# A change to a kernel

A Trainium2 kernel in raw Bass. Each change is traced through the code before it is run; then its result is given, and at the end why.

## The inputs

From the reference program:

~~~python
kernel_name = 'mk_perceiver_d1_seqx_r4_5a2f39'
~~~

The reference program's inputs, by name, type and shape:

~~~text
x: float32 [2, 256, 512]
ctx_2048: float32 [2, 4096, 512]
itok_BxS_0_1023: int32 [2, 256]
L0_xattn_W_kvc: float32 [512, 128]
L0_xattn_W_dq: float32 [512, 192]
L0_xattn_W_uq: float32 [192, 2048]
L0_xattn_W_qr: float32 [192, 1024]
L0_xattn_W_uk: float32 [128, 2048]
L0_xattn_W_kr: float32 [128, 64]
L0_xattn_W_uv: float32 [128, 2048]
L0_xattn_W_o: float32 [2048, 512]
L0_attn_Wq: float32 [512, 1024]
L0_attn_Wk: float32 [512, 512]
L0_attn_Wv: float32 [512, 512]
L0_attn_Wo: float32 [1024, 512]
L0_ffn_w_gate: float32 [1408, 512]
L0_ffn_w_up: float32 [1408, 512]
L0_ffn_w_down: float32 [512, 1408]
L0_ffn_up_reorder_index: int32 [512]
L0_ffn_down_reorder_index: int32 [1408]
~~~

## The kernel

This version passes the check below. Parts that the changes do not touch are left out, as marked.

~~~python
from contextlib import ExitStack
import numpy as np
import concourse.bass as bass
from concourse import mybir
F32 = mybir.dt.float32
BF16 = mybir.dt.bfloat16
I32 = mybir.dt.int32
U32 = mybir.dt.uint32
ALU = mybir.AluOpType
ACT = mybir.ActivationFunctionType
AX = mybir.AxisListType
P = 128
B, S, D = 2, 256, 512
LK = 4096
NT = B * S // P
TPB = S // P
DC = D // P
H, HD, KVC, QC, R = 16, 128, 128, 192, 64
QLO, QHI = P, QC - P
LOOKBACK = 8
WIN = LOOKBACK + 1
GQ = P // H
NG = P // GQ
GK = WIN * GQ
GN = 96
XSCALE = 1.0 / float(np.sqrt(np.float32(HD + R)))
NEG = -1e30
NH, NKV, AD = 16, 8, 64
# ... lines 29 to 33 left out
NB = FI // P
# ... lines 35 to 42 left out
HG = 4
WARM = 2
NP = H // 2
NHG = H // HG
PW = 3 * P
# ... lines 48 to 67 left out
class Own:
    def __init__(self, sem):
        self.sem, self.n = sem, 0
    def inc(self, ins):
        self.n += 1
        ins.then_inc(self.sem, 1)
# ... lines 74 to 96 left out
class Arena:
    def __init__(self, nc, at):
        self.nc, self.at = nc, at
    def put(self, name, shape, dt=F32):
        size = int(np.prod(shape[1:])) * (2 if dt == BF16 else 4)
        t = self.nc.alloc_sbuf_tensor_at(name, shape, dt, offset=self.at)
        self.at += (size + 31) // 32 * 32
        return t
def build(nc, a, out):
    with ExitStack() as es:
        T, A, V, G, SP = nc.tensor, nc.scalar, nc.vector, nc.gpsimd, nc.sync
        def sem(name):
            return es.enter_context(nc.semaphore(name))
# ... lines 110 to 113 left out
        m = Arena(nc, (nc.sbuf_base + 31) // 32 * 32)
        ident, identb = m.put("ident", [P, P]), m.put("identb", [P, P], BF16)
        x1, tab = m.put("x1", [P, NT * D]), m.put("tab", [P, NT * P])
        half, st, st_s = m.put("half", [P, 1]), m.put("st", [P, 12]), m.put("st_s", [P, 12])
        hN, hT = m.put("hN", [P, D]), m.put("hT", [P, D])
        segi, useg_i = m.put("segi", [P, NT], I32), m.put("useg_i", [NT * GQ, NG], I32)
        seg, beg, bstart, qrow = (m.put(n, [P, NT]) for n in ("seg", "beg", "bstart", "qrow"))
        idxc, idxq, di = m.put("idxc", [P, NT], I32), m.put("idxq", [P, NT], I32), m.put("di", [P, NB], I32)
        wsc = m.put("wsc", [P, 2 * NB + D // P])
        wst = [m.put(f"wst{i}", [P, 6]) for i in range(3)]
        tri = m.put("tri", [P, P])
        at_rows = m.at
        cg, wkj = m.put("cg", [P, WIN * D]), m.put("wkj", [P, WIN * 2 * R])
# ... lines 127 to 135 left out
        gq, uq_hi = m.put("gq", [P, NP * PW]), m.put("uq_hi", [P, NP * P])
        at_vo = m.at
        vo = m.put("vo", [P, H * D])
        at_small = m.at
        wqr_hi, qtab = m.put("wqr_hi", [P, NP // 2 * P]), m.put("qtab", [P, NT * P])
        wdq, wkvc, wkr = m.put("wdq", [P, DC * 2 * P]), m.put("wkvc", [P, DC * KVC]), m.put("wkr", [P, 2 * R])
        pat, mtmp = m.put("pat", [NT * GQ, 2 * GK]), m.put("mtmp", [NT * GQ, 4 * GK])
        useg = m.put("useg", [NT * GQ, NG])
# ... lines 144 to 149 left out
        at_pr = m.at
# ... lines 151 to 153 left out
        oc = m.put("oc", [P, P * H])
# ... lines 155 to 160 left out
        m.at = at_kr + 4 * HG * D
        at_qa = m.at
        qa, qr = (m.put(n, [P, P * H]) for n in ("qa", "qr"))
        wqr_lo, tabT, tabX = m.put("wqr_lo", [P, H * R]), m.put("tabT", [P, NT * P]), m.put("tabX", [P, NT * P])
        eg, msk = m.put("eg", [P, NT * P], BF16), m.put("msk", [P, NG * GN], BF16)
        assert m.at <= nc.sbuf_usable_end
        uq_lo = Arena(nc, at_tiles).put("uq_lo", [P, H * HD])
        uk, uv = Arena(nc, at_pt).put("uk", [KVC, H * HD]), Arena(nc, at_oc).put("uv", [KVC, H * HD])
        m = Arena(nc, at_qa)
        wo = [m.put(f"wo{g}", [HD, HG * D]) for g in range(2)]
# ... lines 171 to 177 stand in the diff
        wk, wv = m.put("wk", [P, DC * NKV * AD]), m.put("wv", [P, DC * NKV * AD])
        qwu, qwd = m.put("qwu", [P, DC * FI], BF16), m.put("qwd", [P, NB * D], BF16)
        xf, xm, xq, xqT = m.put("xf", [P, D]), m.put("xm", [P, D], BF16), m.put("xq", [P, D], BF16), m.put("xqT", [P, D], BF16)
        assert m.at <= at_fold
        m = Arena(nc, at_fold)
        wq = m.put("wq", [P, DC * NH * AD])
        assert m.at <= at_vo
        m = Arena(nc, at_vo)
        wao = m.put("wao", [P, 8 * D])
# ... lines 187 to 189 left out
        m = Arena(nc, at_small)
# ... lines 191 to 195 left out
        m = Arena(nc, at_tiles)
# ... lines 197 to 200 left out
        m = Arena(nc, at_scores)
# ... lines 202 to 205 left out
        g, t = [m.put(f"g{i}", [P, FW]) for i in range(2)] + [g2, g3], m.put("t", [P, FI])
        ty = m.put("ty", [P, THALF[0][1] * P])
        rden = [m.put(f"rden{i}", [P, 2 * REP]) for i in range(2)]
        assert m.at <= nc.sbuf_usable_end
        qrows = nc.dram_tensor("q_rows", (NB, P, 2 * D), BF16).ap()
        qdown = nc.dram_tensor("q_down", (DC, P, FI), BF16).ap()
        scales = nc.dram_tensor("q_scales", (2 * NB + D // P, P), F32).ap()
# ... lines 213 to 219 stand in the diff
        s_var, s_rstd, s_hN = sem("s_var"), sem("s_rstd"), sem("s_hN")
        s_var_s, s_rstd_s, s_hN_s = sem("s_var_s"), sem("s_rstd_s"), sem("s_hN_s")
        s_var_f, s_rstd_f, s_xscale = sem("s_var_f"), sem("s_rstd_f"), sem("s_xscale")
        s_idx, s_eg, s_zero, s_msk = sem("s_idx"), sem("s_eg"), sem("s_zero"), sem("s_msk")
# ... lines 224 to 237 left out
        def by_hq(buf, h0, n, step=1):
            return buf.rearrange("p (g h q) -> p h g q", h=H, q=GQ)[:, h0:h0 + (n - 1) * step + 1:step]
# ... lines 240 to 243 left out
        def wq_hi(j):
            return wqr_hi[j % 2 * QHI:(j % 2 + 1) * QHI, j // 2 * P:(j // 2 + 1) * P]
        def gq_hi(h):
            return gq[h % 2 * QHI:(h % 2 + 1) * QHI, h // 2 * PW + 2 * P:(h // 2 + 1) * PW]
        def matmuls(parts):
            for o, terms in parts:
                for n, (l, rh) in enumerate(terms):
                    ins = T.matmul(o, l, rh, start=n == 0, stop=n == len(terms) - 1)
            return ins
# ... lines 253 to 261 stand in the diff
            ps = take(("uk", j))
            if 2 * j % HG == 0:
                T.wait_ge(ld_w[g]["uk"], 16)
            for i in range(2):
                ins = T.transpose(ps.t[:, i * P:(i + 1) * P], uk[:, (2 * j + i) * HD:(2 * j + i + 1) * HD], ident[:])
            ins.then_inc(ps.done[0], 1)
        def pe_query_fold(j):
# ... lines 269 to 271 left out
            T.wait_ge(*at["uk", j].read)
            for i in range(2):
                T.matmul(ps.t[:, i * P:(i + 1) * P], t[:, i * P:(i + 1) * P], t[:, PW + i * P:PW + (i + 1) * P], start=True, stop=True)
            for i in range(2):
                ins = T.matmul(ps.t[i * QHI:(i + 1) * QHI, 2 * P:PW], t[:, 2 * P + i * QHI:2 * P + (i + 1) * QHI],
                               t[:, PW + i * P:PW + (i + 1) * P], start=True, stop=True, tile_position=(0, i * QHI))
            ins.then_inc(ps.done[0], 1)
        def pe_value_transposes(g):
            ps = take(("uv", g))
            T.wait_ge(ld_w[g]["uv"], 16)
            for i in range(HG):
                h = g * HG + i
                ins = T.transpose(ps.t[:, i * P:(i + 1) * P], uv[:, h * HD:(h + 1) * HD], ident[:])
            ins.then_inc(ps.done[0], 1)
        def pe_output_fold(g):
            T.wait_ge(*at["uv", g].read)
            T.wait_ge(ld_w[g]["wo"], 16)
            for i in range(HG):
                ps = take(("vo", g * HG + i))
                T.matmul(ps.t[:], uvT[g % 2][:, i * HD:(i + 1) * HD], wo[g][:, i * D:(i + 1) * D],
                         start=True, stop=True).then_inc(ps.done[0], 1)
        def pe_h_transpose(key, made, no):
            ps = take(key)
            T.wait_ge(made, no + 1)
            for k in range(DC):
                ins = T.transpose(ps.t[:, k * P:(k + 1) * P], hN[:, k * P:(k + 1) * P], ident[:])
            ins.then_inc(ps.done[0], 1)
        def pe_window_transposes(ti, s):
            for jj in range(3):
                ps = take(("wt", ti, 3 * s + jj))
                for k in range(DC):
                    o = (3 * s + jj) * D + k * P
                    ins = T.transpose(ps.t[:, k * P:(k + 1) * P], cg[:, o:o + P], ident[:])
                ins.then_inc(ps.done[0], 1)
        def pe_key_latents(ti, s):
# ... lines 307 to 310 left out
            matmuls([(ps.t[:, 0:3 * P], [(wkvc[:, k * KVC:(k + 1) * KVC], cb[:, k * 3 * P:(k + 1) * 3 * P])
                                         for k in range(DC)])]).then_inc(ps.done[0], 1)
        def pe_output_projection(ti, turn):
            po = take(("xo", ti), obank)
            if ti == 0:
                T.wait_ge(*at["vo", H - 2].read)
                T.wait_ge(*at["vo", H - 1].read)
            for n in range(4):
                T.wait_ge(*at["oc", ti, n].read)
            for h in range(H):
                if turn and h == H // 2:
                    pe_turn(turned(ti + 1, 4))
                ins = T.matmul(po.t[:], oc[:, h * P:(h + 1) * P], vo[:, h * D:(h + 1) * D], start=h == 0, stop=h == H - 1)
            ins.then_inc(po.done[0], 1)
        def pe_turn(pieces):
            for p in pieces:
                T.wait_ge(s_wout, p + 1)
                T.wait_ge(s_identb, 1)
                for n, (o, blocks) in enumerate(halves(p)):
                    ps = take(("wq", p, n))
# ... lines 331 to 334 left out
        def pe_queries(ti, key, bank, lo, hi, first):
# ... lines 336 to 339 left out
            for i in range(4):
                for n in range(2):
                    ins = T.matmul(ps[n].t[:, i * P:(i + 1) * P], hi(first + 2 * i + n), qc[n * QHI:(n + 1) * QHI, P:2 * P],
                                   start=False, stop=i == 3, tile_position=(n * QHI, 0))
                    if i == 3:
                        ins.then_inc(ps[n].done[0], 1)
        def pe_cross(ti):
            T.wait_ge(ld["cg"], 16 * (ti + 1))
            pe_window_transposes(ti, 0)
            for s in range(3):
# ... lines 350 to 352 left out
                    pe_h_transpose(("hT", ti), s_hN, ti)
                if ti == 0 and s == 0:
                    T.wait_ge(ld["wkvc"], 16)
                pe_key_latents(ti, s)
# ... lines 357 to 364 stand in the diff
                ps = take("tabT")
                for k in range(NT):
                    ins = T.transpose(ps.t[:, k * P:(k + 1) * P], qtab[:, k * P:(k + 1) * P], ident[:])
                ins.then_inc(ps.done[0], 1)
            pq = take(("qc", ti))
            T.wait_ge(*at["hT", ti].read)
            if ti == 0:
                T.wait_ge(ld["wdq"], 32)
            matmuls([(pq.t[:, n * P:(n + 1) * P], [(wdq[:, (2 * k + n) * P:(2 * k + n + 1) * P], hT[:, k * P:(k + 1) * P])
# ... lines 374 to 377 left out
            for s in range(3):
                ps = take(("kr", ti, s))
                T.wait_ge(*at["kl", ti, s].read)
                kv = kc[:, 0:NG * GK].rearrange("p (g j q) -> p j g q", g=NG, j=WIN)
                matmuls([(ps.t[:, jj * P:(jj + 1) * P], [(wkj[:, (3 * s + jj) * P:(3 * s + jj + 1) * P], kv[:, 3 * s + jj])])
                         for jj in range(3)]).then_inc(ps.done[0], 1)
            if ti == 0:
                T.wait_ge(ld["wqr"], 48)
                T.wait_ge(*at["g", NP - 1].read)
# ... lines 387 to 391 left out
            for n in range(4):
                ps = take(("kn", ti, n))
                for i in range(4):
                    g = 4 * n + i
                    ins = T.transpose(ps.t[0:GK, i * P:(i + 1) * P], kc[:, g * GK:(g + 1) * GK], ident[:])
# ... lines 397 to 436 left out
        def pe_weights_transposed(ti, n):
            ps = take(("pT", ti, n))
            T.wait_ge(s_prob, 4 * ti + n + 1)
            for i in range(4):
                ins = T.transpose(ps.t[0:GK, i * P:(i + 1) * P], pr[n][:, i * GK:(i + 1) * GK], ident[:])
            ins.then_inc(ps.done[0], 1)
        def pe_project_queries(i, n):
            ps = take(("sq", i, n))
            if i == 0 and n == 0:
                T.wait_ge(ld["wq"], 16)
            matmuls([(ps.t[:], [(hT[:, k * P:(k + 1) * P], wq[:, k * 1024 + n * 512:k * 1024 + (n + 1) * 512])
                                for k in range(DC)])]).then_inc(ps.done[0], 1)
        def pe_project_keys(i):
            ps = take(("sk", i))
            T.wait_ge(*at["shT", i].read)
            if i == 0:
                T.wait_ge(ld["wk"], 16)
            matmuls([(ps.t[:], [(hT[:, k * P:(k + 1) * P], wk[:, k * 512:(k + 1) * 512]) for k in range(DC)])]).then_inc(ps.done[0], 1)
        def pe_project_values(i):
            ps = take(("sv", i))
            if i == 0:
                T.wait_ge(ld["wv"], 16)
            matmuls([(ps.t[:], [(hT[:, k * P:(k + 1) * P], wv[:, k * 512:(k + 1) * 512]) for k in range(DC)])]).then_inc(ps.done[0], 1)
        def pe_project_transposes(i):
            for n in range(2):
                ps = take(("skT", i, n))
                T.wait_ge(s_sn, 3 * i + 1)
                for j in range(4):
                    ins = T.transpose(ps.t[:, j * P:(j + 1) * P], kn2[:, (4 * n + j) * P:(4 * n + j + 1) * P], ident[:])
                ins.then_inc(ps.done[0], 1)
            for n in range(2):
                ps = take(("sqT", i, n))
                T.wait_ge(s_sn, 3 * i + n + 2)
                for j in range(4):
                    ins = T.transpose(ps.t[:, j * P:(j + 1) * P], sn[:, (4 * n + j) * P:(4 * n + j + 1) * P], ident[:])
# ... lines 472 to 476 left out
        def pe_scores(i, u):
# ... lines 478 to 483 left out
            for n, (kh, kt) in enumerate(unit_blocks(i, u)):
                for r in range(REP):
                    h = slice(r * AD, (r + 1) * AD)
# ... lines 487 to 490 left out
        def pe_values(i, u):
# ... lines 492 to 498 left out
            for pair in range(khs[0] // 2, khs[-1] // 2 + 1):
                y = take(("y", i, pair))
                matmuls([(y.t[:, (2 * j + r) * VW:(2 * j + r + 1) * VW],
                          [(x[:, r * 512 + n * P:r * 512 + (n + 1) * P], v1[kt][:, kh * VW:(kh + 1) * VW])
                           for n, (kh, kt) in enumerate(blocks) if kh == 2 * pair + j])
                         for j in range(2) for r in range(REP)]).then_inc(y.done[0], 1)
        def pe_attention_transposes(i):
            for n in range(2):
                ps = take(("yT", i, n))
                T.wait_ge(*at["y", i, 3].read)
                for j in range(4):
                    ins = T.transpose(ps.t[:, j * P:(j + 1) * P], yn[:, (4 * n + j) * P:(4 * n + j + 1) * P], ident[:])
                ins.then_inc(ps.done[0], 1)
        def pe_attention_out(i):
            ps = take(("so", i))
            if i == 0:
                T.wait_ge(ld["wao"], 16)
            for n in range(2):
                T.wait_ge(*at["yT", i, n].read)
            matmuls([(ps.t[:], [(yT[:, k * P:(k + 1) * P], wao[:, k * D:(k + 1) * D]) for k in range(8)])]).then_inc(ps.done[0], 1)
# ... lines 519 to 536 left out
        def pe_t_transposes(i):
            for n, (o, blocks) in enumerate(THALF):
# ... lines 539 to 556 left out
        def tensor_program():
            pe_warm()
            T.wait_ge(ld["ident"], 16)
            pe_query_transposes(0)
            for j in range(NP):
                if j + 1 < NP:
# ... lines 563 to 569 stand in the diff
            pe_project_queries(0, 0)
            pe_project_queries(0, 1)
            pe_project_values(0)
            pe_h_transpose(("shT", 1), s_hN_s, 1)
            pe_turn(turned(NT, 0))
# ... lines 575 to 642 left out
        def copy_out(dst, ps, src):
            A.wait_ge(*ps.done)
            A.activation(dst, src, ACT.Copy).then_inc(ps.read[0], 1)
        def act_query_fold(j):
            if j >= 2:
# ... lines 648 to 657 stand in the diff
            for m in range(9):
                if on_act("wt", m):
                    cb = ct[(3 * ti + m // 3) % 2]
                    if 3 * ti + m // 3 >= 2:
                        c0 = 3 * ti + m // 3 - 2
                        A.wait_ge(*at["kl", c0 // 3, c0 % 3].done)
                    ps = at["wt", ti, m]
                    copy_out(cb[:].rearrange("p (k j q) -> p k j q", k=DC, j=3)[:, :, m % 3, :], ps,
                             ps.t[:].rearrange("p (k q) -> p k q", k=DC))
                if m == 4:
                    act_turned(turned(ti, 0))
                if m % 3 == 2 and m > 2:
# ... lines 670 to 676 stand in the diff
            pq = at["qc", ti]
            A.wait_ge(*pq.done)
            A.activation(qc[:], pq.t[:, 0:2 * P], ACT.Copy).then_inc(pq.read[0], 1)
            if ti == 0:
                A.wait_ge(s_zero, 2)
            for s in range(3):
                ps = at["kr", ti, s]
                copy_out(kr[:, 0:NG * GK].rearrange("p (g j q) -> p j g q", g=NG, j=WIN)[:, 3 * s:3 * s + 3], ps,
# ... lines 685 to 687 left out
            for n in range(4):
                ps = at["qa", ti, n]
                copy_out(by_hq(qa[:], 8 * (n // 2) + n % 2, 4, 2), ps, ps.t[:].rearrange("p (h g q) -> p h g q", h=4, q=GQ))
# ... lines 691 to 715 left out
        def act_quant(pieces):
            for p in pieces:
# ... lines 718 to 720 left out
                for k in range(segs):
                    act.inc(A.activation(w[:, k * n:(k + 1) * n], w[:, k * n:(k + 1) * n], ACT.Copy, scale=s[:, 4 + k:5 + k]))
# ... lines 723 to 726 left out
        def act_turned(pieces):
            for p in pieces:
                last = at["wq", p, len(halves(p)) - 1]
                A.wait_ge(*last.done)
                for n, (o, blocks) in enumerate(halves(p)):
                    ps = at["wq", p, n]
# ... lines 733 to 777 left out
        def act_t_magnitude(i):
# ... lines 779 to 781 left out
            for o, blocks in THALF:
                e = slice(o * P, (o + blocks) * P)
                A.activation(tm[:, e], t[:, e], ACT.Abs, scale=ts[i % 2][:, 4:5]).then_inc(s_tmag, 1)
        def act_t_transposed(i):
            if i:
                A.wait_ge(*ot_at["pd", i - 1].done)
# ... lines 788 to 805 stand in the diff
            act_project_values(0)
            act_turned(turned(NT, 0))
            act_h_transposed(1)
            act_project_transposes(0)
# ... lines 810 to 856 left out
        def dve_layer_norm(xin, st, hN, var, rstd, made, no):
            dve.inc(V.bn_stats(st[:, 0:6], xin))
            V.wait_ge(dve.sem, dve.n)
            dve.inc(V.bn_aggr(st[:, 6:8], st[:, 0:6]))
            V.wait_ge(dve.sem, dve.n)
            V.tensor_scalar(st[:, 8:9], st[:, 7:8], EPS, None, ALU.add).then_inc(var, 1)
            V.wait_ge(rstd, no + 1)
            V.tensor_scalar(hN[:], xin, st[:, 6:7], st[:, 9:10], ALU.subtract, ALU.mult).then_inc(made, 1)
        def dve_rope(ps, heads, cs, sn_, ra_, rb_, signal):
# ... lines 866 to 870 left out
            V.tensor_tensor(av, xv, cs.unsqueeze(1).to_broadcast([P, heads, AD]), ALU.mult).then_inc(signal, 1)
            V.tensor_tensor(bv[:, :, 0:hf], xv[:, :, hf:2 * hf], sn_[:, 0:hf].unsqueeze(1).to_broadcast([P, heads, hf]),
                            ALU.mult).then_inc(signal, 1)
            V.tensor_tensor(bv[:, :, hf:2 * hf], xv[:, :, 0:hf], sn_[:, hf:2 * hf].unsqueeze(1).to_broadcast([P, heads, hf]),
                            ALU.mult).then_inc(ps.read[0], 1)
        def dve_output_projection(ti):
            xin, po = x1[:, ti * D:(ti + 1) * D], ot_at["xo", ti]
            V.wait_ge(*po.done)
            V.tensor_tensor(xin, po.t[:], xin, ALU.add).then_inc(po.read[0], 1)
        def dve_indices():
            V.wait_ge(ld["segi"], 16)
            V.wait_ge(ld["bstart"], 16)
            dve.inc(V.tensor_copy(seg[:], segi[:]))
            V.wait_ge(dve.sem, dve.n)
            dve.inc(V.tensor_scalar(beg[:], seg[:], -float(LOOKBACK), 0.0, ALU.add, ALU.max))
            V.wait_ge(dve.sem, dve.n)
            dve.inc(V.tensor_scalar(beg[:], beg[:], float(LK - WIN), None, ALU.min))
            V.wait_ge(dve.sem, dve.n)
            V.tensor_tensor(idxc[:], beg[:], bstart[:], ALU.add).then_inc(s_idx, 1)
            V.wait_ge(ld["qrow"], 16)
            V.tensor_tensor(idxq[:], qrow[:], beg[:], ALU.subtract).then_inc(s_idx, 1)
        def dve_selection():
            V.wait_ge(ld["ident"], 16)
            V.wait_ge(s_zero, 1)
            V.tensor_copy(eg[0:NT * GQ, :].rearrange("p (t h q) -> p t h q", t=NT, h=H),
                          ident[0:NT * GQ, 0:NT * GQ].rearrange("p (t q) -> p t q", t=NT).unsqueeze(2).to_broadcast([NT * GQ, NT, H, GQ])).then_inc(s_eg, 1)
        def dve_masks():
            V.wait_ge(ld["pat"], 16)
            V.wait_ge(ld["useg"], 16 * NT)
            dve.inc(V.tensor_scalar(useg[:], useg_i[:], -float(LOOKBACK), 0.0, ALU.add, ALU.max))
            V.wait_ge(dve.sem, dve.n)
            dve.inc(V.tensor_scalar(useg[:], useg[:], float(LK - WIN), None, ALU.min))
            V.wait_ge(dve.sem, dve.n)
            dve.inc(V.tensor_tensor(useg[:], useg_i[:], useg[:], ALU.subtract))
            V.wait_ge(dve.sem, dve.n)
            shape = [NT * GQ, 4, GK]
            for b in range(4):
                tv = mtmp[:].rearrange("p (g k) -> p g k", k=GK)
                dve.inc(V.tensor_tensor(tv, pat[:, GK:].unsqueeze(1).to_broadcast(shape),
                                        useg[:, 4 * b:4 * (b + 1)].unsqueeze(2).to_broadcast(shape), ALU.subtract))
                V.wait_ge(dve.sem, dve.n)
                dve.inc(V.scalar_tensor_tensor(mtmp[:], mtmp[:], float(LOOKBACK), mtmp[:], ALU.add, ALU.mult))
                V.wait_ge(dve.sem, dve.n)
                dve.inc(V.tensor_scalar(mtmp[:], mtmp[:], 0.0, NEG, ALU.is_gt, ALU.mult))
                V.wait_ge(dve.sem, dve.n)
                ins = V.tensor_tensor(msk[0:NT * GQ, 4 * b * GN:4 * (b + 1) * GN].rearrange("p (g k) -> p g k", k=GN)[:, :, 0:GK], tv,
                                      pat[:, 0:GK].unsqueeze(1).to_broadcast(shape), ALU.add)
                if b < 3:
                    dve.inc(ins)
                else:
                    ins.then_inc(s_msk, 1)
                V.wait_ge(dve.sem, dve.n)
# ... lines 923 to 936 stand in the diff
            ins.then_inc(s_wkj, 1)
        def dve_tables():
            V.wait_ge(*at["tabT"].read)
            for c in range(2):
                dve.inc(V.tensor_copy(tabX[c * R:(c + 1) * R, :], tabT[(1 - c) * R:(2 - c) * R, :]))
            V.wait_ge(dve.sem, dve.n)
        def dve_rotary_queries(ti, n):
            ps = at["qr", ti, n]
            V.wait_ge(*ps.done)
            for c in range(2):
                rows = slice(c * R, (c + 1) * R)
                src = ps.t[rows, :].rearrange("p (h g q) -> p h g q", h=4, q=GQ)
                for o, tb in enumerate((tabT, tabX) if c == 0 else (tabX, tabT)):
                    tv = tb[rows, ti * P:(ti + 1) * P].rearrange("p (g q) -> p g q", q=GQ).unsqueeze(1).to_broadcast([R, 4, NG, GQ])
                    ins = V.tensor_tensor(by_hq(qr[o * R:(o + 1) * R, :], 2 * n + c, 4, 4), src, tv, ALU.mult)
            ins.then_inc(ps.read[0], 1)
        def dve_output_fold(g):
            for h in range(g * HG + 1, (g + 1) * HG, 2):
                copy_in(vo[:, h * D:(h + 1) * D], at["vo", h], at["vo", h].t[:])
        def dve_cross(ti):
            for s in range(4):
                if s == 1:
# ... lines 959 to 966 stand in the diff
                        if not on_act("wt", m):
                            c0 = 3 * ti + s - 2
                            if c0 >= 0:
                                V.wait_ge(*at["kl", c0 // 3, c0 % 3].done)
# ... lines 971 to 973 left out
                if s:
                    ps = at["kl", ti, s - 1]
                    if ti:
                        V.wait_ge(*at["kn", ti - 1, 3].done)
                    copy_in(kc[:, 0:NG * GK].rearrange("p (g j q) -> p j g q", g=NG, j=WIN)[:, 3 * s - 3:3 * s], ps,
# ... lines 979 to 985 stand in the diff
            else:
                V.wait_ge(*at["sc", ti - 1, 3].done)
            if ti == 0:
                dve_tables()
# ... lines 990 to 995 left out
            for n in range(4):
# ... lines 997 to 1002 left out
                dve.inc(V.tensor_reduce(s[:, 0:4], sv, AX.X, ALU.max))
                V.wait_ge(dve.sem, dve.n)
                V.tensor_tensor(pv, sv, s[:, 0:4].unsqueeze(2).to_broadcast([P, 4, GK]), ALU.subtract).then_inc(ps.read[0], 1)
                dve_quant(ti, 6 + n)
                V.wait_ge(s_exp, 4 * ti + n + 1)
                dve.inc(V.tensor_reduce(s[:, 4:8], pv, AX.X, ALU.add))
# ... lines 1009 to 1013 left out
            for n in range(4):
# ... lines 1015 to 1017 left out
                copy_in(oc[:].rearrange("p (h g q) -> p g h q", h=H, q=GQ)[:, 4 * n:4 * (n + 1)], ps,
                        ps.t[:].rearrange("p (g h q) -> p g h q", h=H, q=GQ))
        def dve_piece_top(p):
# ... lines 1021 to 1029 left out
            dve.inc(V.tensor_reduce(s[:, 0:segs], sv, AX.X, ALU.max, apply_absolute_value=True))
            V.wait_ge(dve.sem, dve.n)
            dve.inc(V.reciprocal(s[:, 2:2 + segs], s[:, 0:segs]))
# ... lines 1033 to 1035 left out
        def dve_piece_round(p):
# ... lines 1037 to 1039 left out
            V.scalar_tensor_tensor(w, x, 1.5 * 2.0 ** 14, w, ALU.max, ALU.add).then_inc(s_wadd, 1)
        def dve_piece_out(p):
# ... lines 1042 to 1044 left out
            V.scalar_tensor_tensor(x, x, 1.5 * 2.0 ** 14, w, ALU.max, ALU.subtract).then_inc(s_wout, 1)
# ... lines 1046 to 1055 left out
        def dve_self_norm(i):
# ... lines 1057 to 1060 left out
            dve_layer_norm(x1[:, i * D:(i + 1) * D], st_s, hN, s_var_s, s_rstd_s, s_hN_s, i)
        def dve_self_rope(i, n):
            cos, sin = tab[:, i * P:i * P + AD], tab[:, i * P + AD:i * P + 2 * AD]
# ... lines 1064 to 1072 left out
        def dve_values(i, pair):
# ... lines 1074 to 1078 left out
            dve.inc(V.reciprocal(rd[:], y.t[:, AD:AD + (2 * REP - 1) * VW + 1:VW]))
            V.wait_ge(dve.sem, dve.n)
            V.tensor_tensor(yn[:, pair * 256:(pair + 1) * 256].rearrange("p (h d) -> p h d", d=AD), yv[:, :, 0:AD],
                            rd[:].unsqueeze(2).to_broadcast([P, 2 * REP, AD]), ALU.mult).then_inc(y.read[0], 1)
# ... lines 1083 to 1086 left out
        def dve_attention_add(i):
            ps, xo = at["so", i], x1[:, i * D:(i + 1) * D]
            V.wait_ge(*ps.done)
            V.tensor_tensor(xo, ps.t[:], xo, ALU.add).then_inc(ps.read[0], 1)
        def dve_x_norm(i):
            w, xin = xs[i % 2], x1[:, i * D:(i + 1) * D]
# ... lines 1093 to 1095 left out
            dve.inc(V.bn_stats(st_f[:, 0:6], xin))
            V.wait_ge(dve.sem, dve.n)
            dve.inc(V.bn_aggr(st_f[:, 6:8], st_f[:, 0:6]))
# ... lines 1099 to 1101 left out
            V.tensor_scalar(st_f[:, 8:9], st_f[:, 7:8], EPS, None, ALU.add).then_inc(s_var_f, 1)
            dve.inc(V.tensor_scalar(xf[:], xin, st_f[:, 6:7], None, ALU.subtract))
# ... lines 1104 to 1106 left out
            dve.inc(V.tensor_reduce(w[:, 0:1], xf[:], AX.X, ALU.max, apply_absolute_value=True))
            V.wait_ge(dve.sem, dve.n)
            dve.inc(V.reciprocal(w[:, 1:2], w[:, 0:1]))
            V.wait_ge(dve.sem, dve.n)
            V.tensor_scalar(w[:, 4:5], w[:, 1:2], FP8_MAX * 2.0 ** 20, None, ALU.mult).then_inc(s_xtop, 1)
            dve.inc(V.tensor_scalar(w[:, 2:3], w[:, 1:2], FP8_MAX, None, ALU.mult))
            V.wait_ge(dve.sem, dve.n)
            dve.inc(V.tensor_scalar(xy[:], xf[:], w[:, 2:3], None, ALU.mult))
            V.wait_ge(s_rstd_f, i + 1)
            V.tensor_scalar(w[:, 3:4], w[:, 0:1], st_f[:, 9:10], -1.0 / FP8_MAX, ALU.mult, ALU.mult).then_inc(s_xscale, 1)
        def dve_x_round(i):
            V.wait_ge(s_xmag, i + 1)
            V.wait_ge(s_xscale, i + 1)
            dve.inc(V.scalar_tensor_tensor(xy[:], xm[:], ROUND, xy[:], ALU.max, ALU.add))
# ... lines 1121 to 1123 left out
            V.scalar_tensor_tensor(xq[:], xm[:], ROUND, xy[:], ALU.max, ALU.subtract).then_inc(s_xq, 1)
# ... lines 1125 to 1143 left out
        def dve_gates(i):
            for c in range(NCH):
# ... lines 1146 to 1150 left out
                dve.inc(V.tensor_reduce(tops[:, c:c + 1], t[:, o:o + n], AX.X, ALU.max, apply_absolute_value=True))
        def dve_t_top(i):
# ... lines 1153 to 1157 left out
            dve.inc(V.tensor_reduce(w[:, 0:1], tops[:], AX.X, ALU.max))
            V.wait_ge(dve.sem, dve.n)
            dve.inc(V.reciprocal(w[:, 3:4], w[:, 0:1]))
            V.wait_ge(dve.sem, dve.n)
            V.tensor_scalar(w[:, 4:5], w[:, 3:4], FP8_MAX * 2.0 ** 20, None, ALU.mult).then_inc(s_ttop, 1)
            dve.inc(V.tensor_scalar(w[:, 1:2], w[:, 3:4], FP8_MAX, None, ALU.mult))
            dve.inc(V.tensor_scalar(w[:, 2:3], w[:, 0:1], -1.0 / FP8_MAX, None, ALU.mult))
        def dve_t_round(i):
# ... lines 1166 to 1168 left out
            for n, (o, blocks) in enumerate(THALF):
                e, y = slice(o * P, (o + blocks) * P), ty[:, 0:blocks * P]
# ... lines 1171 to 1173 left out
                dve.inc(V.tensor_scalar(y, t[:, e], w[:, 1:2], None, ALU.mult))
                V.wait_ge(s_tmag, 2 * i + n + 1)
                V.wait_ge(dve.sem, dve.n)
                dve.inc(V.scalar_tensor_tensor(y, tm[:, e], ROUND, y, ALU.max, ALU.add))
                V.wait_ge(dve.sem, dve.n)
                V.scalar_tensor_tensor(tq[:, e], tm[:, e], ROUND, y, ALU.max, ALU.subtract).then_inc(s_tq, 1)
        def dve_finish(i):
            po, xin = ot_at["pd", i], x1[:, i * D:(i + 1) * D]
# ... lines 1182 to 1188 left out
            V.tensor_tensor(ot[:], ot[:], xin, ALU.add).then_inc(s_ot, 1)
        def vector_program():
            V.memset(hN[:], 0.0).then_inc(s_warm, 1)
            V.wait_ge(ld["ident"], 16)
            V.tensor_copy(identb[:], ident[:]).then_inc(s_identb, 1)
            for j in range(NP):
                ps = at["g", j]
                copy_in(gq[:, j * PW:(j + 1) * PW], ps, ps.t[:, 0:PW])
                if j == 1:
                    dve_indices()
# ... lines 1199 to 1204 stand in the diff
            dve_self_rope(0, 1)
            dve_self_rope(0, 2)
            dve_self_norm(1)
            dve_output_projection(NT - 1)
            dve_project_transposes(0)
# ... lines 1210 to 1274 left out
            dve_finish(3)
        def pool_rstd(st, var, rstd, no):
            G.wait_ge(var, no + 1)
            G.tensor_tensor(st[:, 9:10], st[:, 8:9], half[:], ALU.pow).then_inc(rstd, 1)
# ... lines 1279 to 1285 stand in the diff
                                 bass.IndirectOffsetOnAxis(ap=idxc[:, ti:ti + 1], axis=0)).then_inc(ld["cg"], 16)
        def pool_cross(ti):
            pool_rstd(st, s_var, s_rstd, ti)
            if ti == 0:
                G.wait_ge(*at["vo", H - 1].done)
                G.memset(kr[:, NG * GK:], 0.0).then_inc(s_zero, 1)
# ... lines 1292 to 1301 left out
            for n in range(4):
                pv = pr[n][:].rearrange("p (g k) -> p g k", g=4)
                G.wait_ge(s_rec, 4 * ti + n + 1)
                G.tensor_tensor(pv, pv, sm[n][:, 8:12].unsqueeze(2).to_broadcast([P, 4, GK]), ALU.mult).then_inc(s_prob, 1)
            for place in range(6, 11):
                pool_quant(ti, place)
        def pool_rows(p):
            if p >= 3:
                G.wait_ge(s_wout, p - 2)
            else:
                G.wait_ge(ld["di"], 16)
            G.indirect_dma_start(wr[p % 3][:, 0:2 * D], None, a["w_gu"],
                                 bass.IndirectOffsetOnAxis(ap=di[:, p:p + 1], axis=0)).then_inc(ld_wr[p % 3], 16)
# ... lines 1315 to 1318 left out
        def pool_self_rope(i, n):
# ... lines 1320 to 1323 left out
            G.wait_ge(s_srot, 2 * j + 2)
            G.wait_ge(*ps.read)
            if n == 0:
                if i:
                    G.wait_ge(*at["skT", i - 1, 1].done)
                G.tensor_tensor(kn2[:].rearrange("p (h c d) -> p h c d", h=8, c=2), av.unsqueeze(2).to_broadcast([P, 8, 2, AD]),
                                bv.unsqueeze(2).to_broadcast([P, 8, 2, AD]), ALU.add).then_inc(s_sn, 1)
            else:
                if i:
                    G.wait_ge(*at["sqT", i - 1, n - 1].done)
                G.tensor_tensor(sn[:, (n - 1) * 512:n * 512], sa[j % 2][:], sbb[j % 2][:], ALU.add).then_inc(s_sn, 1)
        def pool_mask(i, u):
            no = unit_no(i, u)
            G.wait_ge(s_px, no + 1)
            if no == 0:
                G.wait_ge(ld["tri"], 16)
            if i % TPB:
                x = px[no % 3][:].rearrange("p (h k q) -> p h k q", k=2, q=P)[:, :, 1, :]
                G.tensor_tensor(x, x, tri[:].unsqueeze(1).to_broadcast([P, 4, P]), ALU.mult).then_inc(s_tri, 1)
            else:
                x = px[no % 3][:].rearrange("p (h q) -> p h q", q=P)
                G.tensor_tensor(x, x, tri[:].unsqueeze(1).to_broadcast([P, 8, P]), ALU.mult).then_inc(s_tri, 1)
        def gpsimd_program():
            G.memset(half[:], -0.5)
            G.memset(msk[:], 0.0)
            G.memset(eg[:], 0.0).then_inc(s_zero, 1)
            pool_gather(0)
            for ti in range(NT):
                G.indirect_dma_start(qtab[:, ti * P:(ti + 1) * P], None, a["rtab"],
                                     bass.IndirectOffsetOnAxis(ap=idxq[:, ti:ti + 1], axis=0)).then_inc(ld["qtab"], 16)
            G.memset(kc[:, NG * GK:], 0.0)
            G.wait_ge(*at["g", NP - 1].done)
            G.memset(kn[:], 0.0)
            for t in pt:
                G.memset(t[:], 0.0)
            G.wait_ge(s_zero, 1)
            for ti in range(NT):
                pool_cross(ti)
            G.wait_ge(*at["kn", NT - 1, 3].done)
            for v in v1:
                ins = G.memset(v[:].rearrange("p (x w) -> p x w", w=VW)[:, :, AD:], 1.0)
# ... lines 1365 to 1400 left out
        def sp_piece(p):
            if NB <= p + 3 < NPC:
                SP.wait_ge(s_wout, p + 1)
                sp_down(p + 3)
            for n in range(len(halves(p))):
                SP.wait_ge(*at["wq", p, n].read)
            if p < NB:
# ... lines 1408 to 1450 stand in the diff
                sp_piece(p)
            SP.wait_ge(*at["wt", NT - 1, 8].done)
            SP.dma_start(wk[:].rearrange("p (k n) -> p k n", k=DC), a["Wk"].rearrange("(k p) n -> p k n", p=P)).then_inc(ld["wk"], 16)
            SP.dma_start(wv[:].rearrange("p (k n) -> p k n", k=DC), a["Wv"].rearrange("(k p) n -> p k n", p=P)).then_inc(ld["wv"], 16)
            sp_piece(11)
            SP.wait_ge(*at["qa", NT - 1, 3].done)
            SP.dma_start(wq[:].rearrange("p (k n) -> p k n", k=DC), a["Wq"].rearrange("(k p) n -> p k n", p=P)).then_inc(ld["wq"], 16)
# ... lines 1458 to 1465 left out
            for j, (w, name) in enumerate(((qwg, "qwg"), (qwu, "qwu"))):
# ... lines 1467 to 1469 left out
            SP.dma_start(wao[:].rearrange("p (k n) -> p k n", k=8), a["Wo"].rearrange("(k p) n -> p k n", p=P)).then_inc(ld["wao"], 16)
            SP.wait_ge(put_sc, 16)
            sv = scales[0:2 * NB, :].rearrange("(c g) p -> g c p", g=2)
            SP.dma_start(wsg[:].rearrange("p (c q) -> p c q", c=NB), sv[0:1].to_broadcast([P, NB, P])).then_inc(ld["wsg"], 16)
            SP.dma_start(wsu[:].rearrange("p (c q) -> p c q", c=NB), sv[1:2].to_broadcast([P, NB, P])).then_inc(ld["wsu"], 16)
            SP.dma_start(wsd[:], scales[2 * NB:, :].rearrange("c p -> (c p)").unsqueeze(0).to_broadcast([P, D])).then_inc(ld["wsd"], 16)
# ... lines 1476 to 1485 left out
def constants():
    f = np.float32
    half = R // 2
    inv = (1.0 / 10000.0 ** (np.arange(half, dtype=np.float64) / half)).astype(f)
    ang = (np.arange(S, dtype=f)[:, None] * inv).astype(f)
    cos, sin = np.cos(ang), np.sin(ang)
    tab = np.concatenate([cos, cos, -sin, sin], axis=1).astype(f)
    far = np.arange(-LK, S, dtype=np.float64)[:, None] * inv.astype(np.float64)
    cos, sin = np.cos(far), np.sin(far)
    q = np.arange(P)
    own = np.where((np.arange(GK)[None, :] % GQ) == (q[:, None] % GQ), 0.0, NEG)
    place = np.broadcast_to(np.arange(GK) // GQ, (P, GK))
    tiles = np.arange(NT)
# ... lines 1499 to 1505 stand in the diff
        "pat": np.concatenate([own, place], axis=1)[:NT * GQ].astype(f),
        "bstart": np.broadcast_to((tiles // TPB * LK).astype(f), (P, NT)).copy(),
    }
NAMES = {
    "x": "x", "ctx": "ctx_2048", "itok": "itok_BxS_0_1023",
    "W_kvc": "L0_xattn_W_kvc", "W_dq": "L0_xattn_W_dq", "W_uq": "L0_xattn_W_uq", "W_qr": "L0_xattn_W_qr",
    "W_uk": "L0_xattn_W_uk", "W_kr": "L0_xattn_W_kr", "W_uv": "L0_xattn_W_uv", "W_o": "L0_xattn_W_o",
    "Wq": "L0_attn_Wq", "Wk": "L0_attn_Wk", "Wv": "L0_attn_Wv", "Wo": "L0_attn_Wo",
    "w_down": "L0_ffn_w_down",
    "d_idx": "L0_ffn_down_reorder_index",
}
def kernel(**inputs):
    import concourse.bacc as bacc
    from concourse.bass_utils import run_bass_kernel_spmd as run
    arrays = {"in_" + k: np.ascontiguousarray(inputs[v]) for k, v in NAMES.items()}
    arrays["in_w_gu"] = np.concatenate([inputs["L0_ffn_w_gate"], inputs["L0_ffn_w_up"]], axis=1)
# ... lines 1522 to 1529 left out
~~~

## The check

Each version is built for the chip and then run in the instruction-level simulator with its race detector on. The run must end, and the outputs must be finite and agree with the reference within bounds. A version can fail by a data race, a semaphore race, a deadlock, NaN or inf, wrong values, a read of memory that it has not written, or a refusal by the build. The simulator fills memory that was never written with NaN and refuses most reads of bytes that still belong to an earlier tile.

## Change 1, to the kernel above

~~~diff
--- before.py
+++ after.py
@@ -171,7 +171,7 @@
         wo += [Arena(nc, at_kr).put("wo2", [HD, HG * D]), Arena(nc, at_wr0).put("wo3", [HD, HG * D])]
         m = Arena(nc, at_wr2)
         tw = [m.put(f"tw{i}", [P, PW + 2 * P]) for i in range(2)]
-        kt9 = Arena(nc, at_pr).put("kt9", [P, WIN * 2 * R])
+        kt9 = Arena(nc, at_pr).put("kt9", [P, WIN * R])
         m = Arena(nc, at_wm)
         uvT = [m.put(f"uvT{i}", [P, HG * HD]) for i in range(2)]
         m = Arena(nc, at_rows)
@@ -213,7 +213,8 @@
         ld = {n: sem("s_ld_" + n) for n in (
             "ident", "segi", "bstart", "pat", "useg", "wdq", "x1", "tab", "wkvc", "wkr", "wqr", "wq", "wk", "wv", "wao", "tri", "cg", "kt9", "qrow", "qtab", "di",
             "qwg", "qwu", "qwd", "wsg", "wsu", "wsd")}
-        ld_w = [{n: sem(f"s_ld_{n}{g}") for n in ("uq_lo", "uq_hi", "uk", "uv", "wo")} for g in range(NHG)]
+        ld_w = [{n: sem(f"s_ld_{n}{g}") for n in ("uq_lo", "uk", "uv", "wo")} for g in range(NHG)]
+        ld_hi = [sem(f"s_ld_uq_hi{n}") for n in range(2)]
         ld_wr, ld_wd = [sem(f"s_ld_wr{i}") for i in range(3)], [sem(f"s_ld_wd{i}") for i in range(3)]
         put_wb, put_sc = [sem(f"s_put_wb{i}") for i in range(3)], sem("s_put_sc")
         stored = sem("s_stored")
@@ -253,9 +254,11 @@
         def pe_query_transposes(j):
             g = 2 * j // HG
             ps = take(("uq", j))
-            for i, k in enumerate(("uq_lo", "uq_lo", "uq_hi")):
-                if 2 * j % HG == 0 and i != 1:
-                    T.wait_ge(ld_w[g][k], 16 if k == "uq_lo" else 32)
+            if 2 * j % HG == 0:
+                T.wait_ge(ld_w[g]["uq_lo"], 16)
+            for i in range(3):
+                if i == 2 and j % (NP // 2) == 0:
+                    T.wait_ge(ld_hi[2 * j // NP], 32)
                 src = uq_lo[:, (2 * j + i) * HD:(2 * j + i + 1) * HD] if i < 2 else uq_hi[:, j * P:(j + 1) * P]
                 ins = T.transpose(ps.t[:, i * P:(i + 1) * P], src, ident[:])
             ins.then_inc(ps.done[0], 1)
@@ -357,8 +360,9 @@
                 if s == 0:
                     pe_turn(turned(ti, 0))
             if ti == 0:
-                for g in range(1, NHG):
+                for g in range(2, NHG):
                     pe_value_transposes(g)
+                for g in range(2, NHG):
                     pe_output_fold(g)
             if ti == 0:
                 T.wait_ge(ld["qtab"], 16 * NT)
@@ -563,7 +567,9 @@
                     pe_query_transposes(j + 1)
                 pe_query_fold(j)
             pe_value_transposes(0)
+            pe_value_transposes(1)
             pe_output_fold(0)
+            pe_output_fold(1)
             for ti in range(NT):
                 pe_cross(ti)
             pe_project_keys(0)
@@ -648,10 +654,11 @@
                 A.wait_ge(*at["g", j - 2].done)
             copy_out(tw[j % 2][:, 0:PW], at["uq", j], at["uq", j].t[:, 0:PW])
             copy_out(tw[j % 2][:, PW:], at["uk", j], at["uk", j].t[:, 0:2 * P])
-        def act_output_fold(g):
+        def act_value_transposes(g):
             if g >= 2:
                 A.wait_ge(*at["vo", (g - 1) * HG - 1].done)
             copy_out(uvT[g % 2][:], at["uv", g], at["uv", g].t[:])
+        def act_output_fold(g):
             for h in range(g * HG, (g + 1) * HG, 2):
                 copy_out(vo[:, h * D:(h + 1) * D], at["vo", h], at["vo", h].t[:])
         def act_cross(ti):
@@ -670,7 +677,9 @@
                     act_quant(qtops(ti, m // 3 - 1))
             copy_out(hT[:], at["hT", ti], at["hT", ti].t[:])
             if ti == 0:
-                for g in range(1, NHG):
+                for g in range(2, NHG):
+                    act_value_transposes(g)
+                for g in range(2, NHG):
                     act_output_fold(g)
             if ti == 0:
                 copy_out(tabT[:], at["tabT"], at["tabT"].t[:])
@@ -788,18 +797,23 @@
             for n, (o, blocks) in enumerate(THALF):
                 ps = at["tq", i, n]
                 copy_out(tqT[:, o * P:(o + blocks) * P], ps, ps.t[:].bitcast(BF16)[:, 0:blocks * P])
-        def act_mask_loads():
-            A.dma_start(pat[:], a["pat"]).then_inc(ld["pat"], 16)
-            for ti in range(NT):
-                A.dma_start(useg_i[ti * GQ:(ti + 1) * GQ, :],
-                            a["itok"].rearrange("b s -> (b s)")[ti * P:(ti + 1) * P].rearrange("(g q) -> q g", q=GQ)).then_inc(ld["useg"], 16)
+        def act_query_rest(n):
+            w = H * HD // 2
+            hi = a["W_uq"][QLO:QC, n * w:(n + 1) * w].rearrange("r (j i n) -> r i j n", i=2, n=HD)
+            for i in range(2):
+                A.dma_start(uq_hi[i * QHI:(i + 1) * QHI, n * w // 2:(n + 1) * w // 2].rearrange("r (j n) -> r j n", n=HD),
+                            hi[:, i]).then_inc(ld_hi[n], 16)
         def scalar_program():
             for g in range(NHG):
                 A.dma_start(uk[:, g * HG * HD:(g + 1) * HG * HD], a["W_uk"][:, g * HG * HD:(g + 1) * HG * HD]).then_inc(ld_w[g]["uk"], 16)
-            act_mask_loads()
+                if g < 2:
+                    act_query_rest(g)
             for j in range(NP):
                 act_query_fold(j)
-            act_output_fold(0)
+            for g in range(2):
+                act_value_transposes(g)
+            for g in range(2):
+                act_output_fold(g)
             for ti in range(NT):
                 act_cross(ti)
             A.wait_ge(*at["kn", NT - 1, 3].done)
@@ -923,14 +937,17 @@
         def dve_key_rotations():
             hf = R // 2
             wv4 = wkj[:].rearrange("p (j c d) -> p j c d", c=2, d=R)
-            tv = kt9[:].rearrange("p (j c d) -> p j c d", c=2, d=R)
+            wv5 = wkj[:].rearrange("p (j c h d) -> p j c h d", c=2, h=2, d=R // 2)
+            tv = kt9[:].rearrange("p (j c d) -> p j c d", c=2, d=R // 2)
             V.wait_ge(ld["wkr"], 48)
             V.wait_ge(ld["kt9"], 16)
             for c in range(2):
-                dve.inc(V.tensor_tensor(wv4[:, :, c, :], tv[:, :, c, :], wkr[:, c * R:(c + 1) * R].unsqueeze(1).to_broadcast([P, WIN, R]),
+                dve.inc(V.tensor_tensor(wv5[:, :, c], tv[:, :, c, :].unsqueeze(2).to_broadcast([P, WIN, 2, R // 2]),
+                                        wkr[:, c * R:(c + 1) * R].rearrange("p (h d) -> p h d", h=2).unsqueeze(1).to_broadcast([P, WIN, 2, R // 2]),
                                         ALU.mult))
             V.wait_ge(dve.sem, dve.n)
-            dve.inc(V.tensor_tensor(wv4[:, :, 0, :], wv4[:, :, 0, :], wv4[:, :, 1, :], ALU.add))
+            for h, op in ((0, ALU.subtract), (1, ALU.add)):
+                dve.inc(V.tensor_tensor(wv5[:, :, 0, h, :], wv5[:, :, 0, h, :], wv5[:, :, 1, h, :], op))
             V.wait_ge(dve.sem, dve.n)
             for c in range(2):
                 ins = V.tensor_copy(wv4[:, :, 1, c * hf:(c + 1) * hf], wv4[:, :, 0, (1 - c) * hf:(2 - c) * hf])
@@ -959,8 +976,8 @@
                     xin = x1[:, ti * D:(ti + 1) * D]
                     if ti:
                         V.wait_ge(*at["hT", ti - 1].done)
-                    else:
-                        V.wait_ge(ld["x1"], 16)
+                    if ti < 2:
+                        V.wait_ge(ld["x1"], 16 * (ti + 1))
                     dve_layer_norm(xin, st, hN, s_var, s_rstd, s_hN, ti)
                 if s < 3:
                     for m in range(3 * s, 3 * s + 3):
@@ -979,7 +996,6 @@
                             ps.t[:, 0:3 * P].rearrange("p (j g q) -> p j g q", j=3, g=NG))
                 dve_quant(ti, s)
             if ti == 0:
-                dve_output_fold(1)
                 dve_output_fold(2)
                 dve_key_rotations()
                 dve_output_fold(3)
@@ -1199,6 +1215,7 @@
                     dve_selection()
             dve_masks()
             dve_output_fold(0)
+            dve_output_fold(1)
             for ti in range(NT):
                 dve_cross(ti)
             dve_self_rope(0, 0)
@@ -1279,7 +1296,7 @@
         def pool_gather(ti):
             if ti == 0:
                 G.wait_ge(s_idx, 2)
-                G.wait_ge(ld_w[NHG - 1]["uq_hi"], 32)
+                G.wait_ge(ld_w[1]["wo"], 16)
             else:
                 G.wait_ge(*at["wt", ti - 1, 8].done)
             G.indirect_dma_start(cg[:], None, a["ctx"].rearrange("b s d -> (b s) d"),
@@ -1408,43 +1425,48 @@
                 SP.dma_start(qrows[p], wm[p % 3][:, 0:2 * D]).then_inc(put_wb[p % 3], 16)
             else:
                 SP.dma_start(qdown[p - NB], wm[p % 3][:]).then_inc(put_wb[p % 3], 16)
-        def sp_heads(g):
-            c = slice(g * HG * HD, (g + 1) * HG * HD)
-            SP.dma_start(uv[:, c], a["W_uv"][:, c]).then_inc(ld_w[g]["uv"], 16)
-            SP.dma_start(wo[g][:].rearrange("p (h d) -> p h d", h=HG), a["W_o"][c, :].rearrange("(h p) d -> p h d", p=HD)).then_inc(ld_w[g]["wo"], 16)
+        def sp_heads(*groups):
+            for g in groups:
+                c = slice(g * HG * HD, (g + 1) * HG * HD)
+                SP.dma_start(uv[:, c], a["W_uv"][:, c]).then_inc(ld_w[g]["uv"], 16)
+            for g in groups:
+                c = slice(g * HG * HD, (g + 1) * HG * HD)
+                SP.dma_start(wo[g][:].rearrange("p (h d) -> p h d", h=HG),
+                             a["W_o"][c, :].rearrange("(h p) d -> p h d", p=HD)).then_inc(ld_w[g]["wo"], 16)
+        def sp_mask_loads():
+            SP.dma_start(pat[:], a["pat"]).then_inc(ld["pat"], 16)
+            for ti in range(NT):
+                SP.dma_start(useg_i[ti * GQ:(ti + 1) * GQ, :],
+                            a["itok"].rearrange("b s -> (b s)")[ti * P:(ti + 1) * P].rearrange("(g q) -> q g", q=GQ)).then_inc(ld["useg"], 16)
         def sync_program():
+            SP.dma_start(ident[:], a["eye"]).then_inc(ld["ident"], 16)
             for g in range(NHG):
                 c = slice(g * HG * HD, (g + 1) * HG * HD)
                 SP.dma_start(uq_lo[:, c], a["W_uq"][0:QLO, c]).then_inc(ld_w[g]["uq_lo"], 16)
-                if g == 0:
-                    SP.dma_start(ident[:], a["eye"]).then_inc(ld["ident"], 16)
-                hi = a["W_uq"][QLO:QC, c].rearrange("r (j i n) -> r i j n", i=2, n=HD)
-                for i in range(2):
-                    SP.dma_start(uq_hi[i * QHI:(i + 1) * QHI, g * HG * HD // 2:(g + 1) * HG * HD // 2].rearrange("r (j n) -> r j n", n=HD),
-                                 hi[:, i]).then_inc(ld_w[g]["uq_hi"], 16)
                 if g == 1:
                     SP.dma_start(segi[:], a["itok"].rearrange("b (t p) -> p (b t)", p=P)).then_inc(ld["segi"], 16)
                     SP.dma_start(bstart[:], a["bstart"]).then_inc(ld["bstart"], 16)
                     SP.dma_start(qrow[:], a["qrow"]).then_inc(ld["qrow"], 16)
-            sp_heads(0)
+            sp_mask_loads()
+            sp_heads(0, 1)
             SP.dma_start(wkvc[:].rearrange("p (k n) -> p k n", k=DC), a["W_kvc"].rearrange("(k p) n -> p k n", p=P)).then_inc(ld["wkvc"], 16)
-            SP.dma_start(x1[:].rearrange("p (t d) -> p t d", t=NT), a["x"].rearrange("b (t p) d -> p (b t) d", p=P)).then_inc(ld["x1"], 16)
-            sp_heads(1)
-            SP.dma_start(di[:], a["d_idx"].rearrange("(c p) -> p c", p=P)).then_inc(ld["di"], 16)
-            sp_heads(2)
+            xt = a["x"].rearrange("b (t p) d -> p (b t) d", p=P)
+            SP.dma_start(x1[:, 0:D], xt[:, 0]).then_inc(ld["x1"], 16)
+            sp_heads(2, 3)
             wd = wdq[:].rearrange("p (k n) -> p k n", k=DC)
             SP.dma_start(wd[:, :, 0:QC], a["W_dq"].rearrange("(k p) n -> p k n", p=P)).then_inc(ld["wdq"], 16)
             SP.dma_start(wd[:, :, QC:], a["W_dq"][:, QLO:QC].rearrange("(k p) n -> p k n", p=P)).then_inc(ld["wdq"], 16)
             SP.wait_ge(*at["g", NP - 1].done)
-            SP.dma_start(kt9[:], a["ktab"].rearrange("j d -> (j d)").unsqueeze(0).to_broadcast([P, WIN * 2 * R])).then_inc(ld["kt9"], 16)
+            SP.dma_start(kt9[:], a["ktab"].rearrange("j d -> (j d)").unsqueeze(0).to_broadcast([P, WIN * R])).then_inc(ld["kt9"], 16)
             SP.dma_start(wkr[:, 0:R], a["W_kr"]).then_inc(ld["wkr"], 16)
             SP.dma_start(wkr[:, R:R + R // 2], a["W_kr"][:, R // 2:R]).then_inc(ld["wkr"], 16)
             SP.dma_start(wkr[:, R + R // 2:2 * R], a["W_kr"][:, 0:R // 2]).then_inc(ld["wkr"], 16)
-            sp_heads(3)
             SP.dma_start(wqr_lo[:], a["W_qr"][0:QLO, :]).then_inc(ld["wqr"], 16)
             hi = a["W_qr"][QLO:QC, :].rearrange("r (j i d) -> r i j d", i=2, d=P)
             for i in range(2):
                 SP.dma_start(wqr_hi[i * QHI:(i + 1) * QHI, :].rearrange("p (j d) -> p j d", d=P), hi[:, i]).then_inc(ld["wqr"], 16)
+            SP.dma_start(di[:], a["d_idx"].rearrange("(c p) -> p c", p=P)).then_inc(ld["di"], 16)
+            SP.dma_start(x1[:, D:].rearrange("p (t d) -> p t d", t=NT - 1), xt[:, 1:]).then_inc(ld["x1"], 16)
             SP.dma_start(tab[:].rearrange("p (t d) -> p t d", t=NT), a["qtab"].rearrange("(t p) d -> p t d", p=P)).then_inc(ld["tab"], 16)
             SP.dma_start(tri[:], a["tri"]).then_inc(ld["tri"], 16)
             for p in range(11):
@@ -1499,7 +1521,7 @@
     return {
         "eye": np.eye(P, dtype=f),
         "tri": np.triu(np.ones((P, P), f)),
-        "ktab": tab[:WIN],
+        "ktab": np.concatenate([tab[:WIN, :half], tab[:WIN, R + half:]], axis=1),
         "qtab": np.concatenate([tab] * B, axis=0),
         "rtab": np.concatenate([cos, cos, sin, -sin], axis=1).astype(f),
         "qrow": (LK + tiles[None, :] % TPB * P + q[:, None]).astype(f),
~~~

### Trace

1. The diff, in order.
 - `kt9` shrinks to `[P, WIN * R]`.
 - The `uq_hi` semaphores in `ld_w` go; two `ld_hi` come.
 - `pe_query_transposes` waits on `uq_lo` per group and on `ld_hi` at j = 0 and 4.
 - PE value transposes and output folds are regrouped as {0,1} before `pe_cross` and {2,3} inside it.
 - ACT splits `act_value_transposes` from `act_output_fold`, grouped likewise.
 - The mask loads leave the ACT queue for SP; ACT issues the `uq_hi` loads.
 - `dve_key_rotations` uses halved tables, with subtract and add.
 - `dve_cross` waits on `ld["x1"]` for 16 at ti=0 and 32 at ti=1.
 - `dve_output_fold(1)` moves before the cross loop.
 - `pool_gather(0)` waits on `ld_w[1]["wo"]`.
 - SP issues `ident` first, groups its heads, delays `di` and loads x1 in two DMAs.
 - `ktab` becomes cos | sin.

2. Is the rotation arithmetic kept? `tab` rows are cos(32), cos(32), -sin(32), sin(32). `tab[:WIN, :half]` is cos and `tab[:WIN, R + half:]` is columns 96..127, +sin, so the table is [9, 64] = 576 values, matching `WIN * R` and the broadcast DMA. Old: c=0 gave w·cos in both halves and c=1 gave swapped w times (-sin, sin), then an add. New: c=1 gives swapped w times (sin, sin), then `(0, ALU.subtract), (1, ALU.add)`. The results agree. The new add and subtract write disjoint halves, read c=1 after `V.wait_ge(dve.sem, dve.n)`, and the final copies wait again. The values hold.

3. Are the operands legal? The output `wv5[:, :, c]` is [P, 9, 2, 32]; both inputs broadcast to that shape, three free dims. `dve_rotary_queries` already runs `tensor_tensor` on [R, 4, NG, GQ], also three free dims. All operands start at partition 0 in SBUF. No build refusal is seen.

4. Does `act_query_rest` cover `uq_hi`? w = 1024. For n=0, source columns 0..1023 hold 4 pairs (j) of 2 heads (i) of 128, into `uq_hi` columns 0..511. For n=1, columns 1024..2047 go to 512..1023. Each has two DMAs of 16 on `ld_hi[n]`. PE at j=0, i=2 waits on `ld_hi[0]` for 32; j=3 reads columns 384..511, inside half 0; j=4 gives `2 * j // NP` = 1 and waits for 32; j=7 reads up to 1023. Each wait is for the full total of its own semaphore, so it cannot be met early.

5. Are the `uq_lo` waits kept? j = 0, 2, 4, 6 wait on g = 0..3, each one DMA. The transpose at i = 0 and 1 follows the wait. This closes.

6. Can the fold regrouping deadlock? PE order: uv0, uv1, vo0..3, vo4..7. ACT: copies uv0, uv1, then vo0, 2, 4, 6. DVE: folds (0) and (1) copy vo1, 3, 5, 7 before `dve_cross(0)`. Each reader drains in PE order. Inside the cross: PE uv2, uv3, vo8..15; ACT copies uv2, uv3, then the even vo; DVE takes fold 2, key rotations, fold 3. The rotations wait only on loads that follow `at["g", NP - 1].done`, which PE passed long before. No cycle appears in the printed lines; the body of `take` is left out.

7. Is `uvT` overwritten while in use? It has two slots. g=2 goes to slot 0 after `at["vo", 3].done`; g=3 goes to slot 1 after `at["vo", 7].done`. Those are the last readers of the former contents. This holds.

8. Do `wo3` and the rest of `sp_heads(2, 3)`, now issued before SP's wait for g, hit a live buffer? `wo3` lies at `at_wr0`, whose size and neighbours are in left-out lines. `wo2` at `at_kr` has its 8192 bytes reserved by `m.at = at_kr + 4 * HG * D`. `uv` group 3 occupies the last quarter of the 8192-byte span starting at `at_oc`, the size of `oc`. The `wo3` neighbourhood cannot be settled from what is printed, and nothing rests on it.

9. Mask loads: `pat` needs 16 and `useg` 16·NT, both full totals, and SP issues them with no prior wait. `di` is issued after g(7); `pool_rows` waits on `ld["di"]`. The gather's new wait on `ld_w[1]["wo"]` is met by a single DMA, and the index wait `s_idx` stays. These close.

10. Now x1. SP issues `SP.dma_start(x1[:, 0:D], xt[:, 0]).then_inc(ld["x1"], 16)`, later `SP.dma_start(x1[:, D:]..., xt[:, 1:]).then_inc(ld["x1"], 16)`. DVE waits `V.wait_ge(ld["x1"], 16 * (ti + 1))`: 16 at ti=0, then 32 at ti=1. At 32 both have landed. At 16, must the sixteen come from the first DMA?

11. What lies between the two issues on SP: heads 2 and 3, `wdq`, then `SP.wait_ge(*at["g", NP - 1].done)`, then kt9, wkr, wqr and di. That PE signal depends on the uq, uk and ident loads and not on x1. SP never waits on `ld["x1"]`, and no printed consumer of the first part precedes the second issue: DVE reaches its 16 wait in `dve_cross(0)` at s=1, after the folds, while the second issue needs only g(7). So both can be in flight at that wait.

12. Does the shared SP queue order them? By the Trainium skill's DMA page, HWDGE completion is not FIFO per issuing engine, and two DMAs in flight on one semaphore let a wait for 16 pass on a mix of increments before the first has landed. The page asks for one semaphore per in-flight slot. Other multi-DMA semaphores in the printed code either wait for the full sum (`wdq` 32, `wkr` 48, `qtab` 16·NT) or order the next issue behind a consumer (`cg`, behind `wt` done). x1 formerly had one DMA and one wait; now it has an intermediate threshold without ordering. `bn_stats` on x1 tile 0 could then read early.

13. Weighing: steps 2 to 7 and 9 hold and step 8 is unseen. The x1 threshold of 16 can be met by increments of either DMA. The ambiguous wait is the root, and the possible early read of x1 is its consequence, so a semaphore race is expected to be reported first. The remaining doubt is whether the simulator takes DMAs from one queue as ordered, in which case the version would pass.

Verdict before the run: it fails with a semaphore race (chance of passing: 24 in 100).

### Result

The version failed with a semaphore race.

~~~text
SemaphoreRace: DVE (I-3412) waits for semaphore $122 s_ld_x1 >= 16, which can be met by SP (I-4769) (incremented it to 16) and also by SP (I-4785) (incremented it to 32): on hardware the wait may pass after either.
~~~

## Trying a fix

Steps 10 to 12 found this: DVE (I-3412) is the ti=0 wait on s_ld_x1 for 16, and SP (I-4769, to 16) and SP (I-4785, to 32) are the two x1 loads. The second load needs its own semaphore; no other printed wait counts a partial total unordered.

~~~diff
--- before.py
+++ after.py
@@ -213,5 +213,5 @@
         ld = {n: sem("s_ld_" + n) for n in (
             "ident", "segi", "bstart", "pat", "useg", "wdq", "x1", "tab", "wkvc", "wkr", "wqr", "wq", "wk", "wv", "wao", "tri", "cg", "kt9", "qrow", "qtab", "di",
-            "qwg", "qwu", "qwd", "wsg", "wsu", "wsd")}
+            "qwg", "qwu", "qwd", "wsg", "wsu", "wsd", "x1r")}
         ld_w = [{n: sem(f"s_ld_{n}{g}") for n in ("uq_lo", "uk", "uv", "wo")} for g in range(NHG)]
         ld_hi = [sem(f"s_ld_uq_hi{n}") for n in range(2)]
@@ -978,5 +978,5 @@
                         V.wait_ge(*at["hT", ti - 1].done)
                     if ti < 2:
-                        V.wait_ge(ld["x1"], 16 * (ti + 1))
+                        V.wait_ge(ld["x1r" if ti else "x1"], 16)
                     dve_layer_norm(xin, st, hN, s_var, s_rstd, s_hN, ti)
                 if s < 3:
@@ -1467,5 +1467,5 @@
                 SP.dma_start(wqr_hi[i * QHI:(i + 1) * QHI, :].rearrange("p (j d) -> p j d", d=P), hi[:, i]).then_inc(ld["wqr"], 16)
             SP.dma_start(di[:], a["d_idx"].rearrange("(c p) -> p c", p=P)).then_inc(ld["di"], 16)
-            SP.dma_start(x1[:, D:].rearrange("p (t d) -> p t d", t=NT - 1), xt[:, 1:]).then_inc(ld["x1"], 16)
+            SP.dma_start(x1[:, D:].rearrange("p (t d) -> p t d", t=NT - 1), xt[:, 1:]).then_inc(ld["x1r"], 16)
             SP.dma_start(tab[:].rearrange("p (t d) -> p t d", t=NT), a["qtab"].rearrange("(t p) d -> p t d", p=P)).then_inc(ld["tab"], 16)
             SP.dma_start(tri[:], a["tri"]).then_inc(ld["tri"], 16)
~~~

Each x1 load now has a semaphore of its own and each wait asks for that load's full 16, so neither can be met by the other. The DVE wait at ti=1 covers the later tiles in program order. The change dropped four semaphores and added two, so one more stays below the old count. The remaining risk is a second fault, likely around `wo3` and the earlier head loads, whose neighbouring buffers stand in left-out lines. Chance of passing: 83 in 100.

The patched version passed the check.

The run confirms the cure: with `x1r`, each load of `x1` has its own semaphore and each DVE wait asks for that semaphore's full 16. No order or overlap is given up, and the split load and regroupings stay. No second fault showed, so the risk that the forecast saw around `wo3`, a guess at left-out lines marked as likely, did not come true here; the patched version was not run on a chip.

## Why change 1 failed

For a wait for at least a count, an increment that it does not count is safe when it is ordered after the wait, or after the increments that the wait counted; the second load's was ordered after neither. The message bears this out, and the Trainium skill's DMA page gives the ground: engines finish independently.

Before the change, one DMA and a wait for its full 16 protected `x1`. On a chip, by that page, `bn_stats` could read parts of tile 0 before they land (not run).

The trace in hindsight. The forecast before the run was right. Steps 10 to 12 decided it and hold. The result settles step 13's doubt: for the wait for 16, the checker does not take the increments of these two DMAs from one queue as ordered. Step 8 (the place of `wo3`) and step 6 (the body of `take`) rested on left-out lines; the patched version keeps the early head loads and both regroupings, and it passed, so the check found no fault there.

To carry over. When several DMAs share one semaphore, as when one load is split, check for each wait below the full total that every DMA it does not count is issued after that wait, or has its increments ordered after the counted ones; otherwise add such an order, wait for the full total, or give the parts semaphores of their own.
